# A change to a kernel

A Trainium2 kernel in Tile for eight cores. Each change is traced through the code before it is run; then its result is given, and at the end why.

## The inputs

From the reference program:

~~~python
kernel_name = 'mk_conv_attn_hybrid_d2_conv_nhwc256_76ab5a'
~~~

The reference program's inputs, by name, type and shape, before any split over the cores:

~~~text
x: bfloat16 [2, 64, 64, 256]
L0_conv_W_lk: bfloat16 [256, 256]
L0_conv_W_rk: bfloat16 [256, 256]
L0_conv_W_lv: bfloat16 [256, 256]
L0_conv_W_rv: bfloat16 [256, 256]
L0_conv_W_out: bfloat16 [256, 256]
L0_conv_ln_agg_g: bfloat16 [256]
L0_conv_ln_agg_b: bfloat16 [256]
L0_conv_W1: bfloat16 [256, 512]
L0_conv_b1: bfloat16 [512]
L0_conv_W2: bfloat16 [512, 256]
L0_conv_b2: bfloat16 [256]
L0_conv_ln2_g: bfloat16 [256]
L0_conv_ln2_b: bfloat16 [256]
L1_attn_Wq: bfloat16 [256, 256]
L1_attn_bq: bfloat16 [256]
L1_attn_Wk: bfloat16 [256, 256]
L1_attn_bk: bfloat16 [256]
L1_attn_Wv: bfloat16 [256, 256]
L1_attn_bv: bfloat16 [256]
L1_ffn_U_i: bfloat16 [256, 256]
L1_ffn_V_i: bfloat16 [256, 256]
L1_ffn_b_i: bfloat16 [256]
L1_ffn_U_f: bfloat16 [256, 256]
L1_ffn_V_f: bfloat16 [256, 256]
L1_ffn_b_f: bfloat16 [256]
L1_ffn_U_c: bfloat16 [256, 256]
L1_ffn_V_c: bfloat16 [256, 256]
L1_ffn_b_c: bfloat16 [256]
L1_ffn_U_o: bfloat16 [256, 256]
L1_ffn_V_o: bfloat16 [256, 256]
L1_ffn_b_o: bfloat16 [256]
~~~

## The kernel

This version passes the check below. Parts that the changes do not touch are left out, as marked.

~~~python
import concourse.bass as bass
import concourse.tile as tile
from concourse import mybir
from concourse.masks import make_identity
from contextlib import ExitStack
BF = mybir.dt.bfloat16
F32 = mybir.dt.float32
AF = mybir.ActivationFunctionType
ALU = mybir.AluOpType
AX = mybir.AxisListType
PSUM = bass.MemoryType.PSUM
GROUPS = [list(range(8))]
W = 24
L = 16
NJ = 64
NH = 2
S0 = NH * L - W
DEPTH = 6
NBLK = 256
TOL = 0.1
ZCAP = 1e20
ALL_OK = 128.0 * 8.0
NV = 258
SBW = 1024 + 4 * NV
def input_shard_spec():
    return {"x": ("core_a", None, None, None)}
def kernel(tc, ins, outs):
    nc = tc.nc
    PE, ACT, DVE, POOL = nc.tensor, nc.scalar, nc.vector, nc.gpsimd
# ... lines 30 to 34 left out
    cp = es.enter_context(tc.tile_pool(name="const", bufs=1))
    big = es.enter_context(tc.tile_pool(name="carry", bufs=1))
    dp = es.enter_context(tc.tile_pool(name="dram", bufs=1, space=bass.MemoryType.DRAM))
    def wload(name, n, eng, pool=cp):
        kt = ins[name].shape[0] // 128
        t = pool.tile([128, kt, n], BF, name="w_" + name)
        eng.dma_start(out=t[:], in_=ins[name][:, :].rearrange("(k p) n -> p k n", p=128))
        return t
    def bload(name, n, pool=cp, eng=nc.gpsimd):
        t = pool.tile([128, n], BF, name="b_" + name)
        eng.dma_start(out=t[:], in_=ins[name][:].unsqueeze(0).to_broadcast([128, n]))
        return t
    def colload(name, n, pool=cp, eng=nc.gpsimd):
        t = pool.tile([128, n], BF, name="c_" + name)
        eng.dma_start(out=t[:], in_=ins[name][:].rearrange("(m p) -> p m", p=128))
        f = pool.tile([128, n], F32, name="cf_" + name)
        POOL.tensor_copy(f[:], t[:])
        return t, f
    def rowload(name, n, pool=cp, eng=nc.gpsimd):
        t = pool.tile([1, n], BF, name="r_" + name)
        eng.dma_start(out=t[:], in_=ins[name][:].unsqueeze(0))
        return t
    l0 = ExitStack()
    wp = l0.enter_context(tc.tile_pool(name="l0", bufs=1))
    xoT = wp.tile([128, 2, 1024], BF, name="xoT")
    early = ExitStack()
    xp1 = early.enter_context(tc.tile_pool(name="xp1", bufs=1, side="right"))
    xTp = xp1.tile([128, 2, 32, 2, 64], BF, name="xTp")
    ident = cp.tile([128, 128], BF, name="ident")
    make_identity(nc, ident[:])
    lkbd = xp1.tile([128, 2, 64, 2, 4, 8], BF, name="lkbd")
    DVE.memset(lkbd[:].rearrange("p m a x h e -> p (m a x h e)"), 0.0)
    att2 = wp.tile([128, 2, 16, 32, 4, 2], BF, name="att2")
    mhalf = cp.tile([128, 8], F32, name="mhalf")
    POOL.memset(mhalf[:], -0.5)
    onesb = cp.tile([128, 128], BF, name="onesb")
    POOL.memset(onesb[:], 1.0)
    xsp = ExitStack()
    xsq = xsp.enter_context(tc.tile_pool(name="xnat", bufs=1, side="right"))
    xon = xsq.tile([128, 8, 256], BF, name="xon")
    w_rk = wload("L0_conv_W_rk", 256, nc.scalar)
    xns = []
    for c in range(4):
        t = xsq.tile([128, 8, 256], BF, name=f"xn{c % 2}")
# ... lines 79 to 99 left out
    U = {g: wload("L1_ffn_U_" + g, 256, nc.gpsimd) for g in gates}
    V = {g: wload("L1_ffn_V_" + g, 256, nc.gpsimd) for g in gates}
    bcol = cp.tile([128, 6], F32, name="bcol")
# ... lines 103 to 105 left out
    epsc = cp.tile([128, 1], F32, name="epsc")
    POOL.memset(epsc[:], 1e-5)
    def act_std(pool, var, scale):
        r = pool.tile([128, 1], F32, name="std")
        ACT.activation(r[:], var, AF.Sqrt, bias=epsc[:], scale=scale)
        return r
    def recip(pool, r):
        ri = pool.tile([128, 1], F32, name="rstd")
        DVE.reciprocal(ri[:], r[:])
        return ri
    def ln_stats(pool, src):
        st = pool.tile([128, 6], F32, name="st")
        DVE.bn_stats(out=st[:], in_=src)
        mv = pool.tile([128, 2], F32, name="mv")
        DVE.bn_aggr(out=mv[:], in_=st[:])
        return mv
    sus = wp.tile([128, 8], F32, name="sus")
    def center(dst, src, n, j):
        su = sus[:, j : j + 1]
        DVE.tensor_reduce(out=su[:n], in_=src, axis=AX.X, op=ALU.add)
        POOL.tensor_scalar(out=su[:n], in0=su[:n], scalar1=1.0 / 256.0, scalar2=0.0, op0=ALU.mult, op1=ALU.add)
        POOL.tensor_scalar(out=dst, in0=src, scalar1=su[:n], scalar2=0.0, op0=ALU.subtract, op1=ALU.add)
    POOL.memset(att2[:].rearrange("p m x y h e -> p (m x y h e)"), 0.0)
    lv = wp.tile([128, 16, 256], BF, name="lv")
    rv = wp.tile([128, 32, 256], BF, name="rv")
    P_pool = l0.enter_context(tc.tile_pool(name="prod", bufs=4))
    rkT = xp1.tile([128, 2, 4096], BF, name="rkT")
    w1g = wp.tile([128, 2, 512], BF, name="w1g")
    cen = wp.tile([128, 2, 256], BF, name="cen")
    POOL.memset(cen[:], -1.0 / 256.0)
    w_outc = wp.tile([128, 2, 256], BF, name="w_outc")
    w_2c = wp.tile([128, 4, 256], BF, name="w_2c")
    dgc = wp.tile([128, 2, 256], BF, name="dgc")
    browc = wp.tile([1, 256], BF, name="browc")
    A = big.tile([128, 2, 256], BF, name="A")
    wvT = big.tile([128, 2, 256], BF, name="wvT")
    bqk = big.tile([128, 2], F32, name="bqk")
    b1row = wp.tile([1, 512], BF, name="b1row")
    brow = wp.tile([1, 256], BF, name="brow")
    sc = 1.0 / (32.0 ** 0.5)
    with ExitStack() as s1:
        psm = s1.enter_context(tc.tile_pool(name="psm", bufs=2, space=PSUM))
        pss = s1.enter_context(tc.tile_pool(name="pss", bufs=1, space=PSUM))
        psx = s1.enter_context(tc.tile_pool(name="psx", bufs=2, space=PSUM))
        def transp(dst, src):
            for g in range(2):
                pt = psx.tile([128, 2, 512], BF, name="psT")
                for m in range(2):
                    for t in range(4):
                        PE.transpose(pt[:, m, t * 128 : t * 128 + 128], src[:, g * 4 + t, m * 128 : m * 128 + 128], ident[:])
                (ACT.copy if g else DVE.tensor_copy)(dst[:, :, g * 512 : g * 512 + 512], pt[:])
        def transp_x(c, src):
            for g in range(2):
                pt = psx.tile([128, 2, 512], BF, name="psT")
                for m in range(2):
                    for t in range(4):
                        PE.transpose(pt[:, m, t * 128 : t * 128 + 128], src[:, g * 4 + t, m * 128 : m * 128 + 128], ident[:])
                a0 = c * 16 + g * 8
                for m in range(2):
                    (ACT.copy if m else DVE.tensor_copy)(
                        xTp[:, m, :, :, a0 : a0 + 8].rearrange("p y h a -> p a h y"),
                        pt[:, m, :].rearrange("p (a h y) -> p a h y", a=8, h=2),
                    )
        def rk_proj(c, m):
            ps = psm.tile([128, 512], F32, name="psm")
            for k in range(2):
                PE.matmul(ps[:], lhsT=w_rk[:, k, m * 128 : m * 128 + 128], rhs=xTp[:, k, :, :, c * 8 : c * 8 + 8].rearrange("p y h a -> p a (y h)"), start=(k == 0), stop=(k == 1))
            (ACT.copy if c % 2 or m else DVE.tensor_copy)(rkT[:, m, c * 512 : c * 512 + 512], ps[:])
        transp_x(0, xns[0])
        transp_x(1, xns[1])
        transp(xoT, xon)
        xod = P_pool.tile([128, 16, 256], BF, name="P")[:].rearrange("p a b -> p (a b)").rearrange("p (m x r a) -> p m x r a", m=2, x=16, r=2)
        for m in range(2):
            POOL.tensor_copy(xod[:, m], xoT[:, m, :].rearrange("p (x a) -> p x a", a=64).unsqueeze(2).to_broadcast([128, 16, 2, 64]))
        for m in range(2):
            for xh in range(2):
                ps = psm.tile([128, 512], F32, name="psm")
                for k in range(2):
                    PE.matmul(ps[:], lhsT=w_lk[:, k, m * 128 : m * 128 + 128], rhs=xoT[:, k, xh * 512 : xh * 512 + 512], start=(k == 0), stop=(k == 1))
                for j in range(4):
                    pr = slice(32 * j, 32 * j + 32)
                    o_, i_ = lkbd[pr, m, :, xh, j, :].rearrange("p a e -> p e a"), ps[pr, :].rearrange("p (e a) -> p e a", a=64)
                    if j % 2:
                        ACT.mul(o_, i_, sc)
                    else:
                        DVE.tensor_scalar(out=o_, in0=i_, scalar1=sc, scalar2=None, op0=ALU.mult)
        for c in range(8):
            if c in (2, 4):
# ... lines 194 to 196 left out
        sp = s1.enter_context(tc.tile_pool(name="smx", bufs=1, side="right"))
        def rv_proj(y):
            ps = psm.tile([128, 512], F32, name="psm")
            for e in range(2):
                for k in range(2):
                    PE.matmul(
                        ps[:, e * 256 : e * 256 + 256], lhsT=xTp[:, k, y + e].rearrange("p h a -> p (h a)"),
                        rhs=w_rv[:, k, :], start=(k == 0), stop=(k == 1),
                    )
            ACT.copy(rv[:, y : y + 2, :].rearrange("p x d -> p (x d)"), ps[:])
        def scores(m):
            S = pss.tile([128, 64, 32], F32, name="S")
# ... lines 209 to 215 left out
            mx = sp.tile([128, 32], F32, name="mx")
            DVE.tensor_reduce(out=mx[:], in_=S[:].rearrange("p a c -> p c a"), axis=AX.X, op=ALU.max)
            E0t = P_pool.tile([128, 16, 256], BF, name="P")
            E0 = E0t[:].rearrange("p a c -> p (a c)").bitcast(F32).rearrange("p (a c) -> p a c", c=32)
            DVE.tensor_tensor(out=E0, in0=S[:], in1=mx[:].unsqueeze(1).to_broadcast([128, 64, 32]), op=ALU.subtract)
            E = sp.tile([128, 64, 32], BF, name="E")
            ACT.activation(E[:].rearrange("p a c -> p (a c)"), E0.rearrange("p a c -> p (a c)"), AF.Exp)
            sm = sp.tile([128, 32], F32, name="sm")
            DVE.tensor_reduce(out=sm[:], in_=E[:].rearrange("p a c -> p c a"), axis=AX.X, op=ALU.add)
            rz = sp.tile([128, 32], F32, name="rz")
            DVE.reciprocal(rz[:], sm[:])
            rzb = sp.tile([128, 32], BF, name="rzb")
            DVE.tensor_copy(rzb[:], rz[:])
            En = sp.tile([128, 64, 32], BF, name=f"En{m}")
# ... lines 230 to 232 left out
        def att_T(m, En):
            for h in range(4):
                psT = psx.tile([128, 8, 2, 32], F32, name="psT")
                for e in range(8):
                    for yh in range(2):
                        PE.matmul(psT[yh * 64 : yh * 64 + 64, e, :, :], lhsT=En[:, :, h * 8 + e], rhs=identv[:, yh], start=True, stop=True)
                for yh in range(2):
                    pr = slice(yh * 64, yh * 64 + 64)
                    (ACT.copy if h % 2 or m else DVE.tensor_copy)(
                        att2[pr, m, :, :, h, yh].rearrange("p (x e) y -> p e x y", x=2),
                        psT[pr],
                    )
# ... lines 245 to 248 left out
        for xx in range(0, 16, 2):
            ps = psm.tile([128, 512], F32, name="psm")
            for e in range(2):
                for k in range(2):
                    PE.matmul(ps[:, e * 256 : e * 256 + 256], lhsT=xod[:, k, xx + e].rearrange("p r a -> p (r a)"), rhs=w_lv[:, k, :], start=(k == 0), stop=(k == 1))
            ACT.copy(lv[:, xx : xx + 2, :].rearrange("p x d -> p (x d)"), ps[:])
        for y in range(0, 32, 2):
            rv_proj(y)
# ... lines 257 to 262 left out
        ps = psm.tile([128, 512], F32, name="psm")
        for k in range(2):
            PE.matmul(ps[0:1, :], lhsT=lb1c[:, k : k + 1], rhs=w_1[:, k, :], start=(k == 0), stop=(k == 1))
        DVE.tensor_tensor(out=b1row[:], in0=ps[0:1, :], in1=b1r[:], op=ALU.add)
        DVE.tensor_tensor(out=brow[:], in0=b2r[:], in1=lb1r[:], op=ALU.add)
# ... lines 268 to 272 left out
        for m in range(2):
            ps = psm.tile([128, 512], F32, name="psm")
# ... lines 275 to 277 left out
        ps = psm.tile([128, 512], F32, name="psm")
# ... lines 279 to 282 left out
        pt = psx.tile([128, 2, 256], BF, name="psT")
        for m in range(2):
            for k in range(2):
                PE.transpose(pt[:, m, k * 128 : k * 128 + 128], wv[:, k, m * 128 : m * 128 + 128], ident[:])
        ACT.copy(wvT[:], pt[:])
    early.close()
    SBs = [big.tile([128, SBW], BF, name=f"SB{h}") for h in range(2)]
    x0d = dp.tile([1024, 256], BF, name="x0d")
    x0a = dp.tile([8, 1024, 256], BF, name="x0a")
    t1F = dp.tile([8, 1024, 256], BF, name="t1F")
    xTF = dp.tile([2, 256, 128, 2, 16], BF, name="xTF")
    GBs = [dp.tile([8, 128, SBW], BF, name=f"GB{h}") for h in range(2)]
    SBV = [SBs[h][:, 1024:].rearrange("p (u n) -> p u n", n=NV) for h in range(2)]
    for h in range(2):
        POOL.memset(SBV[h][:, :, 256:258], 1.0)
    qT = big.tile([128, 2, 16, 64], BF, name="qT")
    mm = big.tile([128, 2, 2], F32, name="mm")
    c1 = big.tile([128, 1], F32, name="c1")
    c2 = big.tile([128, 1], F32, name="c2")
    negM = big.tile([128, 1], F32, name="negM")
    warm = big.tile([128, 1], F32, name="warm")
    with ExitStack() as s3:
        pso = s3.enter_context(tc.tile_pool(name="pso", bufs=2, space=PSUM))
        psa = s3.enter_context(tc.tile_pool(name="psa", bufs=2, space=PSUM))
        psf = s3.enter_context(tc.tile_pool(name="psf", bufs=1, space=PSUM))
        pst = s3.enter_context(tc.tile_pool(name="pst", bufs=1, space=PSUM))
        fp = s3.enter_context(tc.tile_pool(name="ffn", bufs=2))
        sm = s3.enter_context(tc.tile_pool(name="lnsm", bufs=3))
        EN = mybir.EngineType
        T = [dict() for _ in range(8)]
        def product(k):
            t, e, hh = k // 4, (k // 2) % 2, k % 2
            xx = t * 2 + e
            lvb = lv[:, xx : xx + 1, :]
            P = P_pool.tile([128, 16, 256], BF, name="P")
            n = 13 if k % 4 == 2 else 12
            y0 = hh * 16
            DVE.tensor_tensor(out=P[:, :n, :], in0=rv[:, y0 : y0 + n, :], in1=lvb.to_broadcast([128, n, 256]), op=ALU.mult)
            POOL.tensor_tensor(out=P[:, n:, :], in0=rv[:, y0 + n : y0 + 16, :], in1=lvb.to_broadcast([128, 16 - n, 256]), op=ALU.mult)
            return P
        def contract(k, P):
            t, e, hh = k // 4, (k // 2) % 2, k % 2
            xx = t * 2 + e
            if k % 4 == 0:
                T[t]["po"] = pso.tile([128, 2, 2, 32, 4, 2], F32, name="po")
# ... lines 328 to 336 left out
        def sA(t):
            po = T[t]["po"]
            oT = T[t]["oT"] = fp.tile([128, 2, 2, 64], BF, name="oT")
            for m in range(2):
                for j in range(4):
                    pr = slice(32 * j, 32 * j + 32)
                    ACT.copy(oT[pr, m].rearrange("p x (h y) -> p x y h", h=2), po[pr, :, m, :, j, :])
        def sB(t):
            oT = T[t]["oT"]
            ya = T[t]["ya"] = psa.tile([128, 4, 128], F32, name="psa")[:].rearrange("p f n -> p (f n)")[:, 0:256]
            for m in range(2):
                PE.matmul(ya, lhsT=xoT[:, m, t * 128 : t * 128 + 128], rhs=cen[:, m, :], start=(m == 0), stop=False)
            for m in range(2):
                PE.matmul(ya, lhsT=oT[:, m].rearrange("p x y -> p (x y)"), rhs=w_outc[:, m, :], start=False, stop=(m == 1))
            sq = fp.tile([128, 256], BF, name="sq")
            ss = sm.tile([128, 1], F32, name="ss")
            ACT.activation(sq[:], ya, AF.Square, accum_out=ss[:])
            T[t]["s1"] = act_std(sm, ss[:], 1.0 / 256.0)
        def pB(t):
            T[t]["r1"] = recip(sm, T[t]["s1"])
        def sB2(t):
            n1 = T[t]["n1"] = fp.tile([128, 256], BF, name="n1")
            ACT.mul(n1[:], T[t]["ya"], T[t]["r1"][:])
        def sC1(t):
            pT = pst.tile([128, 2, 128], BF, name="pT")
            for m in range(2):
                PE.transpose(pT[:, m, :], T[t]["n1"][:, m * 128 : m * 128 + 128], ident[:])
            nT = T[t]["nT"] = fp.tile([128, 2, 128], BF, name="nT")
            ACT.copy(nT[:], pT[:])
        def sC2(t):
            nT = T[t]["nT"]
            pf = psf.tile([128, 4, 128], F32, name="pf")
            for f in range(4):
                for k in range(2):
                    PE.matmul(pf[:, f, :], lhsT=w1g[:, k, f * 128 : f * 128 + 128], rhs=nT[:, k, :], start=(k == 0), stop=False)
                PE.matmul(pf[:, f, :], lhsT=b1row[0:1, f * 128 : f * 128 + 128], rhs=onesb[0:1, :], start=False, stop=True)
            fT = T[t]["fT"] = fp.tile([128, 4, 128], BF, name="fT")
            ACT.activation(fT[:].rearrange("p f n -> p (f n)"), pf[:].rearrange("p f n -> p (f n)"), AF.Relu)
        def sC3(t):
            nT, fT = T[t]["nT"], T[t]["fT"]
            yb = T[t]["yb"] = psa.tile([128, 4, 128], F32, name="psa")[:].rearrange("p f n -> p (f n)")[:, 0:256]
            PE.matmul(yb, lhsT=onesb[0:1, :], rhs=browc[:], start=True, stop=False)
            for m in range(2):
                PE.matmul(yb, lhsT=nT[:, m, :], rhs=dgc[:, m, :], start=False, stop=False)
            for f in range(4):
                PE.matmul(yb, lhsT=fT[:, f, :], rhs=w_2c[:, f, :], start=False, stop=(f == 3))
            sq = fp.tile([128, 256], BF, name="sq")
            ss = sm.tile([128, 1], F32, name="ss")
            ACT.activation(sq[:], yb, AF.Square, accum_out=ss[:])
            T[t]["s2"] = act_std(sm, ss[:], 1.0 / 256.0)
        def pD(t):
            T[t]["r2"] = recip(sm, T[t]["s2"])
        def sD(t):
            n2 = fp.tile([128, 256], BF, name="n2")
            ACT.mul(n2[:], T[t]["yb"], T[t]["r2"][:])
            ng = fp.tile([128, 256], BF, name="ng")
            DVE.tensor_tensor(out=ng[:], in0=n2[:], in1=g2[:], op=ALU.mult)
            x0 = T[t]["x0"] = fp.tile([128, 256], BF, name="x0")
            DVE.tensor_tensor(out=x0[:], in0=ng[:], in1=b2n[:], op=ALU.add)
            nc.sync.dma_start(out=x0d[t * 128 : t * 128 + 128, :], in_=x0[:])
            T[t]["mv"] = ln_stats(sm, x0[:])
        def sE(t):
            mv, x0 = T[t]["mv"], T[t]["x0"]
            r = recip(sm, act_std(sm, mv[:, 1:2], 1.0))
            xn = SBV[t // 4][:, t % 4, 0:256]
            DVE.tensor_scalar(out=xn, in0=x0[:], scalar1=mv[:, 0:1], scalar2=r[:], op0=ALU.subtract, op1=ALU.mult)
        def sF(t):
            h, u = t // 4, t % 4
            SB = SBs[h]
            xn = SBV[h][:, u, 0:256]
            pT = pst.tile([128, 2, 128], BF, name="pT")
            for m in range(2):
                PE.transpose(pT[:, m, :], xn[:, m * 128 : m * 128 + 128], ident[:])
            ACT.copy(SB[:, 0:1024].rearrange("p (m n) -> p m n", m=2)[:, :, u * 128 : u * 128 + 128], pT[:])
        def sG(h):
            with tc.collective(replica_groups=GROUPS, shared_outs=[GBs[h][:]], sems=1) as cc:
                (s0,) = cc.sems
                i0 = cc.remote_dma_broadcast_einops(GBs[h][:], SBs[h][:], remote_sem=s0, repeat="R p f -> S R p f")
                cc.wait_inc(s0, i0, acquire=[GBs[h][:]])
        def sQ(h, m):
            SB = SBs[h]
            ps = pso.tile([128, 2, 4, 128], F32, name="po")[:, 0]
            for k in range(2):
                PE.matmul(ps.rearrange("p f n -> p (f n)"), lhsT=A[:, k, m * 128 : m * 128 + 128], rhs=SB[:, k * 512 : k * 512 + 512], start=(k == 0), stop=(k == 1))
            sq = T[h]["sqq", m] = fp.tile([128, 512], BF, name="sqq")
            ACT.activation(sq[:], ps.rearrange("p f n -> p (f n)"), AF.Square, bias=bqk[:, m : m + 1])
            T[h]["qp", m] = ps
        def sQ2(h, m):
            ps = T[h]["qp", m]
            DVE.tensor_scalar(
                out=qT[:, m, :, h * 32 : h * 32 + 32].rearrange("p s j -> p j s"),
                in0=ps.rearrange("p f (j s) -> p (f j) s", s=16), scalar1=bqk[:, m : m + 1], scalar2=None, op0=ALU.add,
            )
        def sN(h):
            ps = pso.tile([128, 2, 4, 128], F32, name="po")[:, 0]
            for k in range(2):
                PE.matmul(ps.rearrange("p f n -> p (f n)"), lhsT=onesb[:], rhs=T[h]["sqq", k][:], start=(k == 0), stop=(k == 1))
            T[h]["mmp"] = ps
            if h == 1:
                ACT.activation(warm[:], epsc[:], AF.Exp)
        def sN2(h):
            ps = T[h]["mmp"]
            DVE.tensor_reduce(out=mm[:, h, 0:1], in_=ps.rearrange("p f n -> p (f n)"), axis=AX.X, op=ALU.max)
            if h == 0:
                DVE.tensor_scalar(out=mm[:, 0, 1:2], in0=mm[:, 0, 0:1], scalar1=1e-6, scalar2=None, op0=ALU.max)
                gs = sm.tile([128, 1], F32, name="gs")
                ACT.activation(gs[:], mm[:, 0, 1:2], AF.Sqrt)
                gi = sm.tile([128, 1], F32, name="gi")
                DVE.reciprocal(gi[:], gs[:])
                POOL.tensor_scalar(out=c1[:], in0=gi[:], scalar1=-8.05, scalar2=0.0, op0=ALU.mult, op1=ALU.add)
                POOL.tensor_scalar(out=c2[:], in0=gs[:], scalar1=-8.05, scalar2=0.0, op0=ALU.mult, op1=ALU.add)
            else:
                nm = sm.tile([128, 1], F32, name="nmx")
                DVE.tensor_scalar(out=nm[:], in0=mm[:, 1, 0:1], scalar1=mm[:, 0, 1:2], scalar2=c1[:], op0=ALU.max, op1=ALU.mult)
                DVE.tensor_tensor(out=negM[:], in0=nm[:], in1=c2[:], op=ALU.add)
        stages = {4: sA, 5: sB, 6: pB, 7: sB2, 8: sC1, 9: sC2, 10: sC3, 11: pD, 12: sD, 13: sE, 14: sF}
        extra = {
            27: [lambda: sG(0)], 32: [lambda: sQ(0, 0)], 33: [lambda: sQ2(0, 0), lambda: sQ(0, 1)],
            34: [lambda: sQ2(0, 1), lambda: sN(0)], 35: [lambda: sN2(0)],
        }
        with tc.manual_schedule(engines={EN.PE, EN.Activation, EN.DVE, EN.Pool}):
            prods = {}
            for k in range(4 * 7 + 15):
                if k < 32:
                    prods[k] = product(k)
                if 0 < k <= 32:
                    contract(k - 1, prods.pop(k - 1))
                for d in sorted(stages, reverse=True):
                    t = (k - d) // 4
                    if (k - d) % 4 == 0 and 0 <= t < 8:
                        stages[d](t)
                for f in extra.get(k, ()):
                    f()
            sG(1)
            sQ(1, 0)
            sQ(1, 1)
            sQ2(1, 0)
            sQ2(1, 1)
            sN(1)
            sN2(1)
    l0.close()
    t1 = big.tile([128, 8, 256], BF, name="t1")
    xw = big.tile([128, 2, 16, NJ], BF, name="xw")
    XU = big.tile([128, 6, 16, NH + NJ], BF, name="XU")
    order = (("i", 0), ("i", 1), ("c", 0), ("c", 1), ("o", 0), ("o", 1))
    ap = es.enter_context(tc.tile_pool(name="attn", bufs=1))
    sm = es.enter_context(tc.tile_pool(name="asm", bufs=2))
    ps8 = es.enter_context(tc.tile_pool(name="ps8", bufs=1, space=PSUM))
    PT = es.enter_context(tc.tile_pool(name="PT", bufs=4))
    x0p = ap.tile([128, 8, 256], BF, name="x0p")
    for r in range(2):
        nc.sync.dma_start(out=x0p[r * 64 : r * 64 + 64, :, :], in_=x0d[:, :].rearrange("(j i r) d -> r j i d", r=2, i=8)[r])
    x0b = ap.tile([128, 8, 256], BF, name="x0b")
    POOL.tensor_tensor(out=x0b[:], in0=x0p[:], in1=bv[:].unsqueeze(1).to_broadcast([128, 8, 256]), op=ALU.add)
    tbl = ap.tile([128, 8], F32, name="tbl")
    POOL.memset(tbl[:], 0.0)
    POOL.memset(tbl[:, 0:1], -30000.0)
    POOL.memset(tbl[:, 4:5], -30000.0)
    hb = ap.tile([128, 1], F32, name="hb")
    POOL.tensor_copy(hb[:], tbl[:, bass.ds(pid, 1)])
    qTf = qT[:].rearrange("p m s j -> p m (s j)")
    KV = ap.tile([128, 2, 3, SBW], BF, name="KV")
    for h in range(2):
        for o in range(3):
            slot = b4 + (pid + (o + 1)) % 4
            (nc.sync, nc.gpsimd)[o % 2].dma_start(out=KV[:, h, o : o + 1, :], in_=GBs[h][bass.ds(slot, 1), :, :].rearrange("o p f -> p o f"))
    keys = []
    for t in range(8):
        keys.append((lambda m, t=t: SBs[t // 4][:, m * 512 + (t % 4) * 128 : m * 512 + (t % 4) * 128 + 128], SBV[t // 4][:, t % 4, 0:257]))
    for h in range(2):
        for o in range(3):
            for u in range(4):
                keys.append((
                    lambda m, h=h, o=o, u=u: KV[:, h, o, m * 512 + u * 128 : m * 512 + u * 128 + 128],
                    KV[:, h, o, 1024 + u * NV : 1024 + u * NV + 257],
                ))
    def pbank(name):
        return ps8.tile([128, 512], F32, name=name)
    XB = (("pX", "pX"), ("pX", "pS2"))
    prev = (pid + 7) % 8
    following = (pid + 1) % 8
    rzs = ap.tile([128, 8], F32, name="rzs")
    def tail(c, acc):
        cg = 1 - c
        cs = slice(cg * 8, cg * 8 + 8)
        D = {}
        def f0():
            D["on"] = []
            for t in range(4):
                rz = rzs[:, c * 4 + t : c * 4 + t + 1]
                DVE.reciprocal(rz, acc[t][:, 256:257])
                on = sm.tile([128, 256], BF, name=f"on{t}")
                if c == 0:
                    DVE.tensor_scalar(out=on[:], in0=acc[t][:, :256], scalar1=rz, scalar2=None, op0=ALU.mult)
                else:
                    ACT.mul(on[:], acc[t][:, :256], rz)
                D["on"].append(on)
        def f1():
            px = pbank("pX")
            pb = px[:].bitcast(BF)
            for t in range(4):
                for m in range(2):
                    PE.transpose(pb[:, t * 256 + m * 128 : t * 256 + m * 128 + 128], D["on"][t][:, m * 128 : m * 128 + 128], ident[:])
            ot = D["ot"] = sm.tile([128, 4, 2, 128], BF, name="ot")
            (DVE.tensor_copy if c == 0 else ACT.copy)(ot[:].rearrange("p t m n -> p (t m n)"), pb[:, 0:1024])
            D["mv"] = sm.tile([128, 4, 2], F32, name="mv4")
        def f2(a):
            px = pbank(XB[c][1 - a])
            for e in range(2):
                for m in range(2):
                    PE.matmul(px[:, e * 256 : e * 256 + 256], lhsT=D["ot"][:, 2 * a + e, m, :], rhs=wvT[:, m, :], start=(m == 0), stop=(m == 1))
            i = cg * 4 + 2 * a
            DVE.tensor_tensor(out=t1[:, i : i + 2, :].rearrange("p i d -> p (i d)"), in0=px[:], in1=x0b[:, i : i + 2, :].rearrange("p i d -> p (i d)"), op=ALU.add)
        def f3(a):
            for e in range(2):
                st_ = sm.tile([128, 6], F32, name="st")
                DVE.bn_stats(out=st_[:], in_=t1[:, cg * 4 + 2 * a + e, :])
                DVE.bn_aggr(out=D["mv"][:, 2 * a + e, :], in_=st_[:])
        def f4():
            ve = sm.tile([128, 4], F32, name="ve")
            DVE.tensor_scalar(out=ve[:], in0=D["mv"][:, :, 1], scalar1=1e-5, scalar2=None, op0=ALU.add)
            r = D["r"] = sm.tile([128, 4], F32, name="rstd")
            POOL.tensor_tensor(out=r[:], in0=ve[:], in1=mhalf[:, 0:4], op=ALU.pow)
        def f5(a):
            if a == 0:
                D["xn"] = sm.tile([128, 4, 256], BF, name="xn4")
            for e in range(2):
                t = 2 * a + e
                DVE.tensor_scalar(out=D["xn"][:, t, :], in0=t1[:, cg * 4 + t, :], scalar1=D["mv"][:, t, 0:1], scalar2=D["r"][:, t : t + 1], op0=ALU.subtract, op1=ALU.mult)
        def f6():
            px = pbank(XB[c][0])
            pb = px[:].bitcast(BF)
            for t in range(4):
                for m in range(2):
                    PE.transpose(pb[:, t * 256 + m * 128 : t * 256 + m * 128 + 128], D["xn"][:, t, m * 128 : m * 128 + 128], ident[:])
            for m in range(2):
                (DVE.tensor_copy if c == 0 or m else ACT.copy)(
                    xw[:, m, cs, :].rearrange("p (t r) j -> p t (r j)", r=2),
                    pb[:, 0:1024].rearrange("p (t m n) -> p m t n", t=4, m=2)[:, m],
                )
        def f7(ns):
            for n in ns:
                g, m = order[n]
                ps = pbank(XB[c][n % 2])
                for k in range(2):
                    PE.matmul(ps[:], lhsT=U[g][:, k, m * 128 : m * 128 + 128], rhs=xw[:, k, cs, :].rearrange("p s j -> p (s j)"), start=(k == 0), stop=(k == 1))
                dst, src = XU[:, n, cs, NH:], ps[:].rearrange("p (s j) -> p s j", j=NJ)
                if c == 0 or n % 2 == 0:
                    DVE.tensor_scalar(out=dst, in0=src, scalar1=bcol[:, n : n + 1], scalar2=None, op0=ALU.add)
                else:
                    ACT.activation(dst, src, AF.Identity, bias=bcol[:, n : n + 1])
        def f8():
            hs_ = ap.tile([128, 6, 8, NH], BF, name=f"hsrc{c}")
            POOL.tensor_copy(hs_[:], XU[:, :, cs, NJ:])
            HG = ap.tile([128, 8, 48 * NH], BF, name=f"HG{c}")
            with tc.collective(replica_groups=GROUPS, shared_outs=[HG[:]], sems=1) as cc:
                (s0,) = cc.sems
                i0 = cc.remote_dma_broadcast_einops(HG[:], hs_[:].rearrange("p n s j -> p (n s j)"), remote_sem=s0, repeat="R p f -> S p R f")
                cc.wait_inc(s0, i0, acquire=[HG[:]])
            HGv = HG[:, bass.ds(prev, 1), :].rearrange("p o (n s j) -> p (o n) s j", n=6, s=8)
            POOL.tensor_copy(XU[:, 2:6, cs, 0:NH], HGv[:, 2:6])
            POOL.tensor_scalar(out=XU[:, 0:2, cs, 0:NH], in0=HGv[:, 0:2], scalar1=hb[:], scalar2=0.0, op0=ALU.add, op1=ALU.add)
        return [
            f0, f1, lambda: f2(0), lambda: (f2(1), f3(0)), lambda: (f3(1), f4()), lambda: (f5(0), f5(1), f6()),
            lambda: f7((0, 1, 2)), lambda: f7((3, 4, 5)), f8,
        ]
    SN = ("pS0", "pS1", "pS2")
    for c in range(2):
        acc = [pbank(f"acc{t}") for t in range(4)]
        pend = None
        def av(pend):
            kt, pt = pend
            for t in range(4):
                PE.matmul(acc[t][:, :257], lhsT=pt[:, t * 128 : t * 128 + 128], rhs=keys[kt][1], start=(kt == 0), stop=(kt == 31))
        for kt in range(32):
            ps = pbank(SN[kt % 3])
            for m in range(2):
                PE.matmul(ps[:], lhsT=keys[kt][0](m), rhs=qTf[:, m, (1 - c) * 512 : (1 - c) * 512 + 512], start=(m == 0), stop=(m == 1))
            pt = PT.tile([128, 512], BF, name="PTt")
            ACT.activation(pt[:], ps[:], AF.Exp, bias=negM[:])
            if pend is not None:
                av(pend)
            pend = (kt, pt)
        av(pend)
        if c == 0:
            for f in tail(0, acc):
                f()
            with tc.collective(replica_groups=GROUPS, shared_outs=[x0a[:]], sems=1) as cc:
                (s0,) = cc.sems
                i0 = cc.remote_dma_broadcast_einops(x0a[:], x0d[:], remote_sem=s0, repeat="R t d -> S R t d")
                cc.wait_inc(s0, i0, acquire=[x0a[:]])
        else:
            pieces1 = tail(1, acc)
    hs = big.tile([128, 2, 16, NJ], BF, name="hs")
    with ExitStack() as ls:
        lp = ls.enter_context(tc.tile_pool(name="lstm", bufs=1))
        st = ls.enter_context(tc.tile_pool(name="lst", bufs=2))
        QC = NJ // 2
        cols = [slice(QC * v, QC * v + QC) for v in range(2)]
        banks = (("acc0", "acc1", "acc2"), ("acc3", "pS0", "pS1"))
        def inject(v, s):
            off = (s + S0) // 16 + QC * v
            tiles = []
            for b, nm in enumerate(banks[v]):
                p_ = pbank(nm)
                PE.matmul(p_[:, 0 : 2 * QC], lhsT=ident[:], rhs=XU[:, 2 * b : 2 * b + 2, (s + S0) % 16, off : off + QC], start=True, stop=(s == 0))
                tiles.append(p_)
            return tiles
        snap = lp.tile([128, 2, 2, NJ + 1], BF, name="snap")
        flag = lp.tile([1, 1], mybir.dt.int32, name="flag")
        fin = lp.tile([128, 2, 2, NJ], BF, name="fin")
        FG = lp.tile([128, 8, 5], BF, name="FG")
        okz = lp.tile([128, 1], F32, name="okz")
        m3 = lp.tile([128, 1], F32, name="m3")
        POOL.memset(tbl[:], 1.0)
        POOL.memset(tbl[:, 3:4], 0.0)
        POOL.memset(tbl[:, 7:8], 0.0)
        POOL.tensor_copy(m3[:], tbl[:, bass.ds(pid, 1)])
        m01 = lp.tile([128, 1], F32, name="m01")
        POOL.tensor_scalar(out=m01[:], in0=hb[:], scalar1=0.0, scalar2=0.0, op0=ALU.is_ge, op1=ALU.add)
        fv, sv = fin[:].rearrange("p w m j -> p (w m) j"), snap[:].rearrange("p w m j -> p (w m) j")
        def check_first():
            zx = lp.tile([128, 1], F32, name="zx")
            DVE.tensor_reduce(out=zx[:], in_=rzs[:], axis=AX.X, op=ALU.max)
            DVE.tensor_scalar(out=okz[:], in0=zx[:], scalar1=ZCAP, scalar2=None, op0=ALU.is_le)
            NS = lp.tile([128, 4], BF, name="NS")
            POOL.tensor_copy(NS[:], sv[:, :, 0])
            NG = lp.tile([128, 8, 4], BF, name="NG")
            with tc.collective(replica_groups=GROUPS, shared_outs=[NG[:]], sems=1) as cc:
                (s0,) = cc.sems
                i0 = cc.remote_dma_broadcast_einops(NG[:], NS[:], remote_sem=s0, repeat="R p f -> S p R f")
                cc.wait_inc(s0, i0, acquire=[NG[:]])
            POOL.tensor_copy(sv[:, :, NJ : NJ + 1], NG[:, bass.ds(following, 1), :].rearrange("p o f -> p f o"))
        def check_pre(hf, cf, FB):
            df = lp.tile([128, 4, NJ], BF, name="df")
            for v in range(2):
                nx = slice(QC * v + 1, QC * v + QC + 1)
                DVE.tensor_tensor(out=df[:, 0:2, cols[v]], in0=hf[v], in1=snap[:, 0, :, nx], op=ALU.subtract)
                DVE.scalar_tensor_tensor(out=df[:, 2:4, cols[v]], in0=cf[v][:], scalar=0.5, in1=snap[:, 1, :, nx], op0=ALU.mult, op1=ALU.subtract)
            POOL.tensor_copy(FB[:, 0:2], hf[1][:, :, QC - 1])
            POOL.tensor_scalar(out=FB[:, 2:4], in0=cf[1][:, :, QC - 1], scalar1=0.5, scalar2=0.0, op0=ALU.mult, op1=ALU.add)
            DVE.tensor_scalar(out=df[:, :, NJ - 1], in0=df[:, :, NJ - 1], scalar1=m3[:], scalar2=None, op0=ALU.mult)
            dm = lp.tile([128, 1], F32, name="dm")
            DVE.tensor_reduce(out=dm[:], in_=df[:].rearrange("p w j -> p (w j)"), axis=AX.X, op=ALU.max, apply_absolute_value=True)
            DVE.tensor_scalar(out=FB[:, 4:5], in0=dm[:], scalar1=TOL, scalar2=okz[:], op0=ALU.is_le, op1=ALU.mult)
        def check_post(FGs):
            px = pbank("pX")
            PE.matmul(px[0:1, 0:8], lhsT=onesb[:, 0:1], rhs=FGs[:, :, 4], start=True, stop=True)
            with nc.allow_low_precision(reason="a sum of at most 1024 ones is exact"):
                DVE.tensor_reduce(out=flag[:], in_=px[0:1, 0:8], axis=AX.X, op=ALU.add)
        def check_done(hf, cf):
            for v in range(2):
                POOL.tensor_copy(fin[:, 0, :, cols[v]], hf[v])
                POOL.tensor_scalar(out=fin[:, 1, :, cols[v]], in0=cf[v][:], scalar1=0.5, scalar2=0.0, op0=ALU.mult, op1=ALU.add)
        def check(hf, cf):
            FB = lp.tile([128, 5], BF, name="FB")
            with tc.collective(replica_groups=GROUPS, shared_outs=[FG[:]], sems=1) as cc:
                check_pre(hf, cf, FB)
                (s0,) = cc.sems
                i0 = cc.remote_dma_broadcast_einops(FG[:], FB[:], remote_sem=s0, repeat="R p f -> S p R f")
                cc.wait_inc(s0, i0, acquire=[FG[:]])
            check_post(FG)
            check_done(hf, cf)
        pieces1[0]()
        OB = lp.tile([128, 8, 256], BF, name="OB")
        ov = outs[0].rearrange("b x y d -> (b x y) d").rearrange("(R j i r) d -> r j R i d", R=8, r=2, i=8)
        OL = lp.tile([128, 261], BF, name="OL")
        GL = lp.tile([128, 8, 261], BF, name="GL")
        def last(hf, cf):
            with tc.collective(replica_groups=GROUPS, shared_outs=[GL[:]], sems=1) as cc:
                if hf is not None:
                    check_pre(hf, cf, OL[:, 256:261])
                (s0,) = cc.sems
# ... lines 710 to 713 left out
            for r in range(2):
                (nc.sync, nc.scalar)[r].dma_start(out=ov[r, :, :, 6, :], in_=late[r * 64 : r * 64 + 64, :, :])
            if hf is not None:
                check_post(GL[:, :, 256:261])
                check_done(hf, cf)
                POOL.tensor_copy(FG[:], GL[:, :, 256:261])
        late = lp.tile([128, 8, 256], BF, name="late")
        def send(i):
            OG = late if i == 6 else lp.tile([128, 8, 256], BF, name=f"OG{i}")
            with tc.collective(replica_groups=GROUPS, shared_outs=[OG[:]], sems=1) as cc:
                (s0,) = cc.sems
                i0 = cc.remote_dma_broadcast_einops(OG[:], OB[:, i, :], remote_sem=s0, repeat="R p f -> S p R f")
                cc.wait_inc(s0, i0, acquire=[OG[:]])
            if i < 6:
                for r in range(2):
                    nc.sync.dma_start(out=ov[r, :, :, i, :], in_=OG[r * 64 : r * 64 + 64, :, :])
        def emit(i):
            pp = pbank("pX")
            pb = pp[:].bitcast(BF)
            for m in range(2):
                PE.transpose(pb[:, m * 128 : m * 128 + 128], hs[:, m, 2 * i : 2 * i + 2, :].rearrange("p s j -> p (s j)"), ident[:])
            DVE.tensor_tensor(out=OL[:, 0:256] if i == 7 else OB[:, i, :], in0=pb[:, :256], in1=t1[:, i, :], op=ALU.add)
            if i < 7:
                send(i)
        def run(s0, s1, h, hc, live):
            h, hc, cn, tl, gt = list(h), list(hc), [None, None], [None, None], [None, None]
            def mms(v):
                if h[v] is not None:
                    for n, (g, m) in enumerate(order):
                        for k in range(2):
                            PE.matmul(
                                tl[v][n // 2][:, (n % 2) * QC : (n % 2) * QC + QC], lhsT=V[g][:, k, m * 128 : m * 128 + 128],
                                rhs=h[v][:, k, :], start=False, stop=(n % 2 == 1 and k == 1),
                            )
            def gate(v, b):
                g_ = st.tile([128, 2, QC], BF, name=f"gt{v}{b}")
                ACT.activation(g_[:].rearrange("p m n -> p (m n)"), tl[v][b][:, 0 : 2 * QC], (AF.Sigmoid, AF.Tanh, AF.Sigmoid)[b])
                gt[v] = (gt[v] if b else []) + [g_]
            def mulig(v):
                cn[v] = st.tile([128, 2, QC], BF, name=f"cn{v}")
                dst = cn[v] if hc[v] is None else st.tile([128, 2, QC], BF, name=f"ig{v}")
                DVE.tensor_tensor(out=dst[:], in0=gt[v][0][:], in1=gt[v][1][:], op=ALU.mult)
                return dst
            def addc(v, ig):
                if hc[v] is not None:
                    DVE.tensor_tensor(out=cn[v][:], in0=ig[:], in1=hc[v][:], op=ALU.add)
            def newh(v, s):
                tcn = st.tile([128, 2, QC], BF, name=f"tcn{v}")
                ACT.activation(tcn[:], cn[v][:], AF.Tanh)
                if s >= W:
                    h[v] = hs[:, :, s - W, cols[v]]
                else:
                    ht = st.tile([128, 2, QC], BF, name=f"ht{v}")
                    h[v] = ht[:]
                DVE.tensor_tensor(out=h[v], in0=gt[v][2][:], in1=tcn[:], op=ALU.mult)
                if live and s == W - 1:
                    POOL.tensor_copy(snap[:, 0, :, cols[v]], h[v])
                    POOL.tensor_scalar(out=snap[:, 1, :, cols[v]], in0=cn[v][:], scalar1=0.5, scalar2=0.0, op0=ALU.mult, op1=ALU.add)
            def newhc(v):
                hc[v] = st.tile([128, 2, QC], BF, name=f"hc{v}")
                DVE.tensor_tensor(out=hc[v][:], in0=h[v], in1=cn[v][:], op=ALU.mult)
            keep = []
            def warmup(n):
                if not keep:
                    keep.append(pbank("pS2"))
                for _ in range(n):
                    PE.matmul(keep[0][:, 0:128], lhsT=V["i"][:, 0, 0:128], rhs=KV[:, 0, 0, 0:128], start=True, stop=True)
            todo = pieces1[1:] if live else []
            def piece():
                if todo:
                    todo.pop(0)()
# ... lines 785 to 824 left out
        ms.enter_context(tc.manual_schedule(engines={EN.PE, EN.Activation, EN.DVE, EN.Pool}))
        hcur, cn = run(0, W + L, (None, None), (None, None), True)
        last(hcur, cn)
        ms.close()
        def sweep():
            DVE.tensor_copy(sv[:, :, 1 : NJ + 1], fv[:, :, 0:NJ])
            POOL.tensor_scalar(out=sv[:, :, 0:1], in0=FG[:, bass.ds(prev, 1), 0:4].rearrange("p o f -> p f o"), scalar1=m01[:], scalar2=0.0, op0=ALU.mult, op1=ALU.add)
            hc = st.tile([128, 2, 64], BF, name="hc")
            DVE.tensor_tensor(out=hc[:], in0=snap[:, 0, :, 0:NJ], in1=snap[:, 1, :, 0:NJ], op=ALU.mult)
            DVE.tensor_scalar(out=hc[:], in0=hc[:], scalar1=2.0, scalar2=None, op0=ALU.mult)
            hl, cl = run(W, W + L, [snap[:, 0, :, c_] for c_ in cols], [hc[:, :, c_] for c_ in cols], False)
            check(hl, cl)
        def failed():
            return tc.If(nc.values_load(flag[0:1, 0:1], min_val=0, max_val=8192) < int(ALL_OK))
        def refine(depth):
            sweep()
            if depth > 1:
                with failed():
                    refine(depth - 1)
        with failed():
            refine(DEPTH)
            for i in range(8):
                emit(i)
            last(None, None)
            with failed():
                exact_path(tc, nc, ins, outs, lp, pbank, GBs, x0a, t1F, xTF, A, bqk, wvT, bv, mhalf, ident, bcol, U, V, order)
    es.close()
def exact_path(tc, nc, ins, outs, lp, pbank, GBs, x0a, t1F, xTF, A, bqk, wvT, bv, mhalf, ident, bcol, U, V, order):
    PE, ACT, DVE, POOL = nc.tensor, nc.scalar, nc.vector, nc.gpsimd
    with tc.tile_pool(name="fk", bufs=1) as fk, tc.tile_pool(name="fw", bufs=1) as fw:
        KF = fk.tile([128, 8, SBW], BF, name="KF")
        for b in range(2):
# ... lines 857 to 859 left out
            with tc.For_i(0, 4) as o:
                for h in range(2):
                    for u in range(4):
                        exact_tile(tc, nc, fw, pbank, KF, b, o, h, u, x0a, t1F, xTF, A, bqk, wvT, bv, mhalf, ident)
        Hst = fk.tile([128, 2, 2], BF, name="Hst")
        Cst = fk.tile([128, 2, 2], BF, name="Cst")
# ... lines 866 to 869 left out
        with tc.For_i(0, NBLK) as blk:
            XB = fw.tile([128, 2, 2, 16], BF, name="XB")
            tt = fw.tile([32, 256], BF, name="tt")
# ... lines 873 to 875 left out
            XF = fw.tile([128, 6, 2, 16], BF, name="XF")
            for n, (g, m) in enumerate(order):
                ps = pbank("pX")
                for k in range(2):
                    PE.matmul(ps[:, 0:32], lhsT=U[g][:, k, m * 128 : m * 128 + 128], rhs=XB[:, :, k, :], start=(k == 0), stop=(k == 1))
                DVE.tensor_scalar(out=XF[:, n].rearrange("p b s -> p (b s)"), in0=ps[:, 0:32], scalar1=bcol[:, n : n + 1], scalar2=None, op0=ALU.add)
            hB = fw.tile([128, 2, 2, 16], BF, name="hB")
            hc = None
            for s in range(16):
                gt = []
                for gi, fn in enumerate((AF.Sigmoid, AF.Tanh, AF.Sigmoid)):
                    p_ = pbank(f"acc{gi}")
                    PE.matmul(p_[:, 0:4], lhsT=ident[:], rhs=XF[:, 2 * gi : 2 * gi + 2, :, s], start=True, stop=False)
                    for mm_ in range(2):
                        g, m = order[2 * gi + mm_]
                        for k in range(2):
                            rhs = Hst[:, k, :] if s == 0 else hB[:, k, :, s - 1]
                            PE.matmul(p_[:, 2 * mm_ : 2 * mm_ + 2], lhsT=V[g][:, k, m * 128 : m * 128 + 128], rhs=rhs, start=False, stop=(mm_ == 1 and k == 1))
                    g_ = fw.tile([128, 2, 2], BF, name=f"fg{gi}")
                    ACT.activation(g_[:].rearrange("p m b -> p (m b)"), p_[:, 0:4], fn)
                    gt.append(g_)
                cn = fw.tile([128, 2, 2], BF, name="fcn")
                DVE.tensor_tensor(out=cn[:], in0=gt[0][:], in1=gt[1][:], op=ALU.mult)
                DVE.tensor_tensor(out=cn[:], in0=cn[:], in1=(Cst if s == 0 else hc)[:], op=ALU.add)
                tcn = fw.tile([128, 2, 2], BF, name="ftc")
                ACT.activation(tcn[:], cn[:], AF.Tanh)
                DVE.tensor_tensor(out=hB[:, :, :, s], in0=gt[2][:], in1=tcn[:], op=ALU.mult)
                hc = fw.tile([128, 2, 2], BF, name="fhc")
# ... lines 904 to 906 left out
            pp = pbank("pS0")
            pb = pp[:].bitcast(BF)
            for m in range(2):
                PE.transpose(pb[0:32, m * 128 : m * 128 + 128], hB[:, m].rearrange("p b s -> p (b s)"), ident[:])
            oo = fw.tile([32, 256], BF, name="oo")
            DVE.tensor_tensor(out=oo[:], in0=pb[0:32, 0:256], in1=tt[:], op=ALU.add)
            for b in range(2):
                nc.sync.dma_start(out=ob[b, bass.ds(blk, 1), :, :].rearrange("o s d -> (o s) d"), in_=oo[b * 16 : b * 16 + 16, :])
def exact_tile(tc, nc, fw, pbank, KF, b, o, h, u, x0a, t1F, xTF, A, bqk, wvT, bv, mhalf, ident):
    PE, ACT, DVE, POOL = nc.tensor, nc.scalar, nc.vector, nc.gpsimd
    t = h * 4 + u
    xq = fw.tile([128, 2, 128], BF, name="xq")
    DVE.tensor_copy(xq[:], KF[:, bass.ds(o + h * 4, 1), 0:1024].rearrange("p o (m n) -> p (o m) n", m=2)[:, :, u * 128 : u * 128 + 128])
    qf = fw.tile([128, 2, 128], BF, name="qf")
# ... lines 921 to 925 left out
    def score(kc):
        ps = pbank("pS0")
        for m in range(2):
            PE.matmul(ps[:], lhsT=qf[:, m, :], rhs=KF[:, kc, m * 512 : m * 512 + 512], start=(m == 0), stop=(m == 1))
        return ps
    mx = fw.tile([128, 8], F32, name="fmx")
    for kc in range(8):
        DVE.tensor_reduce(out=mx[:, kc : kc + 1], in_=score(kc)[:], axis=AX.X, op=ALU.max)
    ng = fw.tile([128, 1], F32, name="fng")
    DVE.tensor_reduce(out=ng[:], in_=mx[:], axis=AX.X, op=ALU.max)
    DVE.tensor_scalar(out=ng[:], in0=ng[:], scalar1=-1.0, scalar2=None, op0=ALU.mult)
    zs = fw.tile([128, 8], F32, name="fzs")
    acc = pbank("acc0")
    for kc in range(8):
        P = fw.tile([128, 512], BF, name="fP")
        ACT.activation(P[:], score(kc)[:], AF.Exp, bias=ng[:], accum_out=zs[:, kc : kc + 1])
        px = pbank("pS1")
        pb = px[:].bitcast(BF)
        for e in range(4):
            PE.transpose(pb[:, e * 128 : e * 128 + 128], P[:, e * 128 : e * 128 + 128], ident[:])
        PTf = fw.tile([128, 512], BF, name="fPT")
        DVE.tensor_copy(PTf[:], pb[:, 0:512])
        for e in range(4):
            PE.matmul(acc[:, 0:256], lhsT=PTf[:, e * 128 : e * 128 + 128], rhs=KF[:, kc, 1024 + e * NV : 1024 + e * NV + 256], start=(kc == 0 and e == 0), stop=(kc == 7 and e == 3))
    z = fw.tile([128, 1], F32, name="fz")
    DVE.tensor_reduce(out=z[:], in_=zs[:], axis=AX.X, op=ALU.add)
    DVE.reciprocal(z[:], z[:])
    on = fw.tile([128, 256], BF, name="fon")
    DVE.tensor_scalar(out=on[:], in0=acc[:, 0:256], scalar1=z[:], scalar2=None, op0=ALU.mult)
    px = pbank("pS1")
    pb = px[:].bitcast(BF)
    for m in range(2):
        PE.transpose(pb[:, m * 128 : m * 128 + 128], on[:, m * 128 : m * 128 + 128], ident[:])
    ot = fw.tile([128, 2, 128], BF, name="fot")
    DVE.tensor_copy(ot[:].rearrange("p m n -> p (m n)"), pb[:, 0:256])
    px = pbank("pX")
    for m in range(2):
        PE.matmul(px[:, 0:256], lhsT=ot[:, m, :], rhs=wvT[:, m, :], start=(m == 0), stop=(m == 1))
    x0t = fw.tile([128, 256], BF, name="fx0")
    nc.sync.dma_start(out=x0t[:], in_=x0a[bass.ds(o + 4 * b, 1), t * 128 : t * 128 + 128, :].rearrange("o p d -> (o p) d"))
    xb = fw.tile([128, 256], BF, name="fxb")
    DVE.tensor_tensor(out=xb[:], in0=x0t[:], in1=bv[:], op=ALU.add)
    tn = fw.tile([128, 256], BF, name="ftn")
    DVE.tensor_tensor(out=tn[:], in0=px[:, 0:256], in1=xb[:], op=ALU.add)
    nc.sync.dma_start(out=t1F[bass.ds(o + 4 * b, 1), t * 128 : t * 128 + 128, :].rearrange("o p d -> (o p) d"), in_=tn[:])
    st = fw.tile([128, 6], F32, name="fst")
    DVE.bn_stats(out=st[:], in_=tn[:])
    mv = fw.tile([128, 2], F32, name="fmv")
    DVE.bn_aggr(out=mv[:], in_=st[:])
    ve = fw.tile([128, 1], F32, name="fve")
    DVE.tensor_scalar(out=ve[:], in0=mv[:, 1:2], scalar1=1e-5, scalar2=None, op0=ALU.add)
    r = fw.tile([128, 1], F32, name="fr")
    POOL.tensor_tensor(out=r[:], in0=ve[:], in1=mhalf[:, 0:1], op=ALU.pow)
    xn = fw.tile([128, 256], BF, name="fxn")
    DVE.tensor_scalar(out=xn[:], in0=tn[:], scalar1=mv[:, 0:1], scalar2=r[:], op0=ALU.subtract, op1=ALU.mult)
    px = pbank("pS1")
    pb = px[:].bitcast(BF)
    for m in range(2):
        PE.transpose(pb[:, m * 128 : m * 128 + 128], xn[:, m * 128 : m * 128 + 128], ident[:])
    xt = fw.tile([128, 2, 128], BF, name="fxt")
    DVE.tensor_copy(xt[:].rearrange("p m n -> p (m n)"), pb[:, 0:256])
    xv = xTF[:].rearrange("b (o k) p m s -> b o k p m s", o=4)
    for m in range(2):
# ... lines 989 to 993 left out
~~~

## The check

Each version is built for the chip and then run in the instruction-level simulator with its race detector on. The run must end, and the outputs must be finite and agree with the reference within bounds. A version can fail by a data race, a semaphore race, a deadlock, NaN or inf, wrong values, a read of memory that it has not written, or a refusal by the build. The simulator fills memory that was never written with NaN and refuses most reads of bytes that still belong to an earlier tile. Tile gives a tile its slot at its first write; tiles of one tag take their slots in the order in which the code first writes them, while other ready work may be reordered; a deadlock over slots is found when the kernel is built.

## Change 1, to the kernel above

~~~diff
--- before.py
+++ after.py
@@ -553,10 +553,8 @@
                 DVE.bn_stats(out=st_[:], in_=t1[:, cg * 4 + 2 * a + e, :])
                 DVE.bn_aggr(out=D["mv"][:, 2 * a + e, :], in_=st_[:])
         def f4():
-            ve = sm.tile([128, 4], F32, name="ve")
-            DVE.tensor_scalar(out=ve[:], in0=D["mv"][:, :, 1], scalar1=1e-5, scalar2=None, op0=ALU.add)
             r = D["r"] = sm.tile([128, 4], F32, name="rstd")
-            POOL.tensor_tensor(out=r[:], in0=ve[:], in1=mhalf[:, 0:4], op=ALU.pow)
+            POOL.tensor_scalar(out=r[:], in0=D["mv"][:, :, 1], scalar1=1e-5, scalar2=-0.5, op0=ALU.add, op1=ALU.pow)
         def f5(a):
             if a == 0:
                 D["xn"] = sm.tile([128, 4, 256], BF, name="xn4")
@@ -597,8 +595,7 @@
             POOL.tensor_copy(XU[:, 2:6, cs, 0:NH], HGv[:, 2:6])
             POOL.tensor_scalar(out=XU[:, 0:2, cs, 0:NH], in0=HGv[:, 0:2], scalar1=hb[:], scalar2=0.0, op0=ALU.add, op1=ALU.add)
         return [
-            f0, f1, lambda: f2(0), lambda: (f2(1), f3(0)), lambda: (f3(1), f4()), lambda: (f5(0), f5(1), f6()),
-            lambda: f7((0, 1, 2)), lambda: f7((3, 4, 5)), f8,
+            f0, f1, lambda: f2(0), lambda: (f2(1), f3(0)), lambda: (f3(1), f4()), lambda: None, lambda: (f5(0), f5(1)), f6, lambda: f7((0, 1)), lambda: f7((2, 3)), lambda: f7((4, 5)), f8,
         ]
     SN = ("pS0", "pS1", "pS2")
     for c in range(2):
~~~

### Trace

1. Hunk by hunk.
 - Hunk 1: `f4` drops tag `ve` (pool `sm`, [128,4] F32) and its DVE add. The Pool `tensor_tensor` pow with `mhalf` becomes one Pool `tensor_scalar` on `D["mv"][:, :, 1]` with immediates 1e-5 and -0.5, into `rstd`.
 - Hunk 2: the list returned by `tail` goes from 9 to 12 entries. `lambda: None` is inserted, `f5` pair and `f6` are split, and `f7` goes from (3,3) to (2,2,2). Tags concerned: `xn4`, `pX`, `pS2`, `XU`.

2. Arithmetic of `f4`. Before: ve = var + 1e-5, then ve ^ -0.5, since `POOL.memset(mhalf[:], -0.5)`. After: op0 add 1e-5, op1 pow -0.5, in that order. The value is the same up to fp32 rounding; no order reversal is requested.

3. Operands of the new instruction. `mv4` is [128,4,2] F32, so `[:, :, 1]` is [128,4] with a step of 2 elements, starting 4 bytes in: aligned for fp32. `rstd` is [128,4]; shapes agree. Both lie in `sm`, an SBUF pool, so the ban on GpSimd in PSUM is not touched. Is pow legal on this engine? The printed code already runs `op=ALU.pow` on Pool in `tensor_tensor`, and Pool `tensor_scalar` with two immediates as in `center`. The combination is new, and the Trainium skill does not say whether it is allowed; this stays a small residual risk.

4. Who writes the variances before Pool reads them? `f3(0)` writes `mv4` rows 0 and 1, `f3(1)` rows 2 and 3, each by `DVE.bn_aggr(out=D["mv"][:, 2 * a + e, :]`. `f3(1)` runs in the same piece just before `f4()`. The dependence was DVE to DVE to Pool and is now DVE to Pool directly. Tile tracks this read of the `mv4` tile and emits the semaphore wait; no hand-written wait went with the removed add.

5. Slots. `ve` had no other reader inside `tail`; `exact_tile` uses its own `fve`. `rstd` in this `sm` (asm, bufs=2) is taken once for c=0 and once for c=1, so no slot is reused. `mhalf` remains used in `exact_tile`. Space shrinks.

6. First tail, c=0: `for f in tail(0, acc): f()` calls all 12 entries in order. `lambda: None` is callable and harmless. f5(0) creates `D["xn"]`, f5(1) fills t=2,3, then f6 reads all four. `f7` covers n = 0..5 exactly once: (0,1), (2,3), (4,5). All c=0 banks are `pX`, and each tile is evacuated in its own `f7` iteration.

7. Second tail, c=1: `pieces1[0]()` runs f0 and `todo = pieces1[1:]` now holds 11 entries instead of 8. Does f8 still come before the first use of its columns? `inject` reads slot (s+8) % 16: s=0 reads 8, s=7 reads 15, s=8 reads 0. Slots 8..15 come from c=0 (cg=1); slots 0..7 come from c=1 (cg=0). So the eleven pieces must be traced before `inject(v, 8)`. If `piece()` ran only once per step for steps 0..7, the last three would be late and slot 0 would be read unwritten. The calls to `piece` lie in the lines left out of `run`, so this cannot be counted here. With a call for each half v there would be 16 places.

8. Banks in c=1. XB[1] is (`pX`, `pS2`). f7 pair (0,1) takes pX then pS2; (2,3) the same; (4,5) the same. The old triple (3,4,5) started on pS2, but alternation over n is unchanged, so each bank sees the same order of `f7` tiles. Each is read by its DVE or ACT evacuation in the same call, so no tile is held over between pieces. `f6` alone uses pX and both copies follow its transposes.

9. Could `keep` on `pS2` block f7? `warmup` writes one `pS2` tile repeatedly; a piece taking `pS2` between two warmups would wait on a release that comes after a later warmup. Where `warmup` is called is also left out. The printed tail itself leaves no live pS2 tile between pieces.

10. Engine order inside the manual schedule: `f5` is DVE after Pool's pow, and the empty piece lies between them; it only gives Pool time. `f6` reads `xn4` on PE after DVE, a tracked dependence. `f8` remains last, after all six `XU` writes, so its `hs_` copy of columns `NJ:` reads written data.

11. Weighing. The riskiest new access is Pool's strided read of `mv4`, closed by both `bn_aggr` writers preceding it and Tile's tracked dependence. What remains open is the number of `piece` calls before step 8, a late f8 giving an unwritten read, and the Pool pow form. No printed line shows a failure; the forecast is a pass with that reserve.

Verdict before the run: it passes the check (chance of passing: 74 in 100).

### Result

The version was refused by the build.

~~~text
AssertionError: tensor_scalar on nc.gpsimd: op0=add and op1=pow must each be one of bypass, add, subtract, mult, max, min, is_equal, is_gt, is_ge, is_le, is_lt, the Pool engine's TENSOR_SCALAR op set (neuron-cc: NCC_IXCG966 "Instruction engine check failed (Pool)"; a bit-vector op pair is a Vector-engine-only form there, NCC_IBIR766). not_equal and the bit-vector ops run on nc.vector.tensor_scalar; divide, pow, mod and abs_max on neither engine's tensor_scalar
~~~

## Trying a fix

Steps 3 and 11 of the trace left the Pool pow form open as a risk, and that is the fault: the assertion refuses `op0=add and op1=pow` in the `POOL.tensor_scalar` of `f4`, because pow is outside Pool's TENSOR_SCALAR set and, by the message, on neither engine's `tensor_scalar`. A repair needs pow in the `tensor_tensor` form against `mhalf`, with the epsilon added before it.

~~~diff
--- before.py
+++ after.py
@@ -554,6 +554,8 @@
                 DVE.bn_aggr(out=D["mv"][:, 2 * a + e, :], in_=st_[:])
         def f4():
+            ve = sm.tile([128, 4], F32, name="ve")
+            POOL.tensor_scalar(out=ve[:], in0=D["mv"][:, :, 1], scalar1=1e-5, scalar2=0.0, op0=ALU.add, op1=ALU.add)
             r = D["r"] = sm.tile([128, 4], F32, name="rstd")
-            POOL.tensor_scalar(out=r[:], in0=D["mv"][:, :, 1], scalar1=1e-5, scalar2=-0.5, op0=ALU.add, op1=ALU.pow)
+            POOL.tensor_tensor(out=r[:], in0=ve[:], in1=mhalf[:, 0:4], op=ALU.pow)
         def f5(a):
             if a == 0:
~~~

Pool now adds twice in `tensor_scalar`, a pair that `f8` already uses, and takes pow in the `tensor_tensor` form of the passing version. Both steps of the statistic stay on Pool, and `ve` returns at its old size. The open risk is the list of 12 pieces: eleven remain after `pieces1[0]()`, and the calls of `piece` are left out, so a late `f8` could still leave `XU` unwritten at `inject(v, 8)`. Chance of passing: 77 in 100.

The patched version deadlocked.

~~~text
concourse.bass_interp.DeadlockException: Deadlock detected!
Tile pS2_4050 (needed by I-4051, InstMatmult from kernel.py::582) is waiting for a slot of tag 'pS2' (without tag= or offset=, a tile's tag is its name) of pool 'ps8' (bufs=1); all of that tag's slots are held by pS2_4030.
If the tiles on a line above must be live at the same time, raise bufs= for their tag or give some of them another tag.
Core 0, ins I-4052, InstMatmult from kernel.py::582 deadlocked waiting for instruction I-4051, InstMatmult from kernel.py::582 to start in instruction I-4052
Core 0, ins I-4053, InstActivation from kernel.py::587 deadlocked waiting for instruction I-4052, InstMatmult from kernel.py::582 to complete in instruction I-4053
Core 0, ins I-4054, InstMatmult from kernel.py::743 deadlocked waiting for instruction I-4052, InstMatmult from kernel.py::582 to start in instruction I-4054
[cut]
~~~

### A second try, on top of the first

The first fault is gone: the build accepts `f4`, and a second fault that the refusal hid now shows. In `f7` (line 582) I-4051 needs pS2_4050, while pS2_4030 holds the only slot of `pS2`; I-4053 at line 587 is the ACT evacuation of that odd n. Every `pS2` tile of `tail` is read in its own call, so the holder is likely `keep`, which `warmup` takes once and goes on writing: its release then lies behind the waiting matmul on PE. The new list sets this off, with eleven pieces after `pieces1[0]()` against eight before, so an `f7` likely falls behind the first `warmup`. A repair has to restore nine entries; merging `f1` to `f4` does so and keeps the empty piece and the splits.

~~~diff
--- before.py
+++ after.py
@@ -598,5 +598,6 @@
             POOL.tensor_scalar(out=XU[:, 0:2, cs, 0:NH], in0=HGv[:, 0:2], scalar1=hb[:], scalar2=0.0, op0=ALU.add, op1=ALU.add)
         return [
-            f0, f1, lambda: f2(0), lambda: (f2(1), f3(0)), lambda: (f3(1), f4()), lambda: None, lambda: (f5(0), f5(1)), f6, lambda: f7((0, 1)), lambda: f7((2, 3)), lambda: f7((4, 5)), f8,
+            f0, lambda: (f1(), f2(0), f2(1), f3(0), f3(1), f4()), lambda: None, lambda: (f5(0), f5(1)), f6,
+            lambda: f7((0, 1)), lambda: f7((2, 3)), lambda: f7((4, 5)), f8,
         ]
     SN = ("pS0", "pS1", "pS2")
~~~

Nine entries leave eight in `todo`, as in the passing version: the last `f7` is again the seventh and `f8` the eighth, so both regain their places before `warmup` and `inject(v, 8)`. The merged piece takes `pX`, `pS2` and `pX` for c=1, each tile evacuated before its tag is taken again, and its order of calls is unchanged. The remaining risk is a dependence on left-out lines between the early pieces, which looks small. Chance of passing: 92 in 100.

The patched version passed the check.

The run confirms that the split-off epsilon and the nine entries together pass; no chip ran it. The patch cures both faults. It gives up the single-instruction form of `f4` and the separate calls of `f1`, `f2` and `f3`. The first try's "A repair needs pow in the `tensor_tensor` form" was too strong: `act_std` and `recip` show another form, Sqrt on ACT and then a reciprocal on DVE. That `keep` held `pS2_4030` and that nine entries put the last `f7` before `warmup` were guesses at left-out lines. "A repair has to restore nine entries" is unproven: no run shows that nine is the limit.

## Why change 1 failed

The first rule comes from the message: the Pool engine's `tensor_scalar` has its own op set, and pow lies outside it. Before the change these lines were protected because the exponent was a tensor operand, `mhalf`, in Pool's `tensor_tensor`.

The second run showed a fault in the regrouped list, which the refusal had hidden. A tag of `ps8` has one slot, and a tile that wants it must wait for the last use of the tile that holds it. PE takes its work in the written order under the manual schedule. If a new `pS2` tile is first written between two uses of the held one, the release lies behind the wait, and nothing can move. Before the change the `f7` pieces fitted among the left-out calls of `piece` and `warmup` without this. The last run passed after regrouping alone, so the grouping of the pieces brought the deadlock about; that `keep` was the holder remains likely, since the calls of `warmup` are left out.

On a chip. The build refuses this version, so no program exists and nothing reaches a chip.

The trace in hindsight. Step 3 went wrong. It joined an op from one instruction, pow in `tensor_tensor`, to the form of another, `tensor_scalar` with two immediates. It noted that the combination was new, but called this "a small residual risk", and the forecast was a pass.

The printed code held a hint: in the printed lines `mhalf`, a tile filled with -0.5, serves only to feed pow as a tensor operand, in `f4` and again in `exact_tile`. Every Pool `tensor_scalar` printed in the kernel before the change uses only mult, add, subtract or is_ge. That suggests the restriction but does not prove it; the rule itself is printed only in the message.

Step 9 described the wait on `pS2` that the second run then showed, and left it open because the calls of `warmup` are left out. Step 11 dropped it from its list of open points and named the strided read as the riskiest access; the op pair and the longer list were both riskier. Whether a late `f8` would also leave `XU` unwritten, the question of step 7, no run showed.

To carry over. When two instructions are fused into one `tensor_scalar`, check each ALU op against that instruction's own op set on the engine that runs it; `pow` being accepted in Pool's `tensor_tensor` does not make it legal in `tensor_scalar`. When a list of interleaved pieces grows, check that no piece takes a PSUM tag between the first write and the last use of a tile that holds the tag's only slot.
